# A change to a kernel

A Trainium2 kernel in raw Bass. Each change is traced through the code before it is run; then its result is given, and at the end why.

## The inputs

From the reference program:

~~~python
kernel_name = 'mk_seq_preln_d1_jaxref_r8_ceedd5'
_drawn_inputs = setup_inputs
def setup_inputs(seed: int=0):
    np.random.seed(seed)
    _w = jnp.asarray
    def _L0_attn_setup():
        import jax, jax.numpy as jnp
        import numpy as np
        DIM = 128
        HEADS = 16
        HEAD_DIM = 64
        WINDOW = 64
        key = jax.random.key(seed)
        ks = jax.random.split(key, 9)
        s = lambda fan_in: 1.0 / np.sqrt(fan_in)
        x = jax.random.normal(ks[0], (2, 256, DIM), dtype=jnp.float32)
        W1 = jax.random.uniform(ks[1], (DIM, DIM), jnp.float32, -s(DIM), s(DIM))
        b1 = jax.random.uniform(ks[2], (DIM,), jnp.float32, -s(DIM), s(DIM))
        W2 = jax.random.uniform(ks[3], (DIM, DIM), jnp.float32, -s(DIM), s(DIM))
        b2 = jax.random.uniform(ks[4], (DIM,), jnp.float32, -s(DIM), s(DIM))
        Wg = jax.random.uniform(ks[5], (3 * HEADS * HEAD_DIM, DIM), jnp.float32, -s(DIM), s(DIM))
        bg = jax.random.uniform(ks[6], (3 * HEADS * HEAD_DIM,), jnp.float32, -s(DIM), s(DIM))
        Wo = jax.random.uniform(ks[7], (DIM, HEADS * HEAD_DIM), jnp.float32, -s(HEADS * HEAD_DIM), s(HEADS * HEAD_DIM))
        bo = jax.random.uniform(ks[8], (DIM,), jnp.float32, -s(HEADS * HEAD_DIM), s(HEADS * HEAD_DIM))
        return {'x': x, 'W1': W1, 'b1': b1, 'W2': W2, 'b2': b2, 'Wg': Wg, 'bg': bg, 'Wo': Wo, 'bo': bo}
    _L0_attn_in = _L0_attn_setup()
    def _L0_ffn_setup():
        import jax, jax.numpy as jnp
        import numpy as np
        N_EMBD = 128
        N_STATE = 512
        key = jax.random.key(seed)
        k_x, k_w1, k_b1, k_w2, k_b2 = jax.random.split(key, 5)
        x = jax.random.normal(k_x, (4, 256, N_EMBD), dtype=jnp.float32)
        w1 = jax.random.normal(k_w1, (N_EMBD, N_STATE), dtype=jnp.float32) * (1.0 / np.sqrt(N_EMBD))
        b1 = jax.random.normal(k_b1, (N_STATE,), dtype=jnp.float32) * 0.02
        w2 = jax.random.normal(k_w2, (N_STATE, N_EMBD), dtype=jnp.float32) * (1.0 / np.sqrt(N_STATE))
        b2 = jax.random.normal(k_b2, (N_EMBD,), dtype=jnp.float32) * 0.02
        return {'x': x, 'w1': w1, 'b1': b1, 'w2': w2, 'b2': b2}
    _L0_ffn_in = _L0_ffn_setup()
    _d = {'L0_attn_x': _L0_attn_in['x'], 'L0_attn_W1': _L0_attn_in['W1'], 'L0_attn_b1': _L0_attn_in['b1'], 'L0_attn_W2': _L0_attn_in['W2'], 'L0_attn_b2': _L0_attn_in['b2'], 'L0_attn_Wg': _L0_attn_in['Wg'], 'L0_attn_bg': _L0_attn_in['bg'], 'L0_attn_Wo': _L0_attn_in['Wo'], 'L0_attn_bo': _L0_attn_in['bo'], 'L0_ffn_w1': _L0_ffn_in['w1'], 'L0_ffn_b1': _L0_ffn_in['b1'], 'L0_ffn_w2': _L0_ffn_in['w2'], 'L0_ffn_b2': _L0_ffn_in['b2']}
    _x0 = _d['L0_attn_x']
    _d['L0_attn_x'] = jax.random.normal(jax.random.fold_in(jax.random.key(seed), 1), (32, 256, 128), dtype=_x0.dtype)
    del _x0
    return _d
def setup_inputs(seed=0):
    import zlib
    import numpy as np
    out = dict(_drawn_inputs(seed))
    spreads = {}
    factors = {'L0_attn_W1': 8.0,
     'L0_attn_b1': 8.0,
     'L0_attn_W2': 3.973,
     'L0_attn_b2': 2.733,
     'L0_attn_bo': 8.197,
     'L0_ffn_b1': 5.085,
     'L0_ffn_b2': 3.33}
    for name, (base, spread) in spreads.items():
        noise = np.random.default_rng([zlib.crc32(name.encode()), seed]).standard_normal(out[name].shape)
        drawn = base * np.exp(spread * noise) if base else spread * noise
        out[name] = jnp.asarray(drawn.astype(out[name].dtype))
    for name, factor in factors.items():
        out[name] = (out[name] * factor).astype(out[name].dtype)
    return out
~~~

## The kernel

This version passes the check below. Parts that the changes do not touch are left out, as marked.

~~~python
from contextlib import ExitStack
import concourse.bass as bass
from concourse import mybir
F32 = mybir.dt.float32
F32R = mybir.dt.float32r
ACT = mybir.ActivationFunctionType
ALU = mybir.AluOpType
P = 128
BATCH, SEQ, DIM = 32, 256, 128
HEADS, HEAD_DIM, WINDOW = 16, 64, 64
HIDDEN = 512
PAIRS = HEADS // 2
GROUP = 2 * SEQ
BLOCKS = GROUP // P
GROUPS = BATCH * SEQ // GROUP
SLOTS = 2 * PAIRS
HCHUNKS = HIDDEN // P
SCALE = HEAD_DIM ** -0.5
EPS = 1e-5
MASKED = -3.0e38
KEYS = [min(SEQ, P * (i + 1) + WINDOW) for i in range(2)]
M_OFF = [0, KEYS[0]]
PT_FROM = P - WINDOW
B_QKV, B_1, B_2, B_O, B_F1, B_F2 = 0, 24, 25, 26, 27, 31
N_BIAS = 32
W_1, W_2, W_G, W_O, W_F1, W_F2 = 0, 128, 256, 3328, 4352, 4864
N_W = 5376
def preln_block(nc, x, w1t, w2t, wgt, wot, fw1, fw2, biases, out):
    ctx = ExitStack()
    with ctx:
        def sb(name, shape, dt=F32):
            return ctx.enter_context(nc.sbuf_tensor(name, shape, dt))
        def sem(name):
            return ctx.enter_context(nc.semaphore(name))
        x_all = sb("x_all", [P, GROUPS * BLOCKS * DIM])
        bias = sb("bias", [P, N_BIAS])
        neg_b1 = sb("neg_b1", [P, 1])
        w_hi = sb("w_hi", [P, N_W], F32R)
        w_lo = sb("w_lo", [P, N_W], F32R)
        work = sb("work", [P, 12 * 512])
        w_raw = work[:, 0:N_W]
        probs = work[:, 0:8 * 512].rearrange("p (r h c) -> p r h c", r=4, h=2)
        probs_t = work[:, 8 * 512:12 * 512].rearrange("p (r h c) -> p r h c", r=2, h=2)
        ident = sb("ident", [P, P])
# ... lines 45 to 53 left out
        z1 = sb("z1", [P, GROUP])
        e1 = sb("e1", [P, GROUP])
        s_hi = sb("s_hi", [P, GROUP], F32R)
        s_lo = sb("s_lo", [P, GROUP], F32R)
# ... lines 58 to 61 left out
        k_hi = sb("k_hi", [P, 2, 2, GROUP], F32R)
        k_lo = sb("k_lo", [P, 2, 2, GROUP], F32R)
        v = sb("v", [P, BLOCKS, HEADS * HEAD_DIM])
        o_hi = sb("o_hi", [P, PAIRS, GROUP], F32R)
        o_lo = sb("o_lo", [P, PAIRS, GROUP], F32R)
# ... lines 67 to 71 left out
        g_f32 = [z1, e1]
        bank = [ctx.enter_context(nc.psum_tensor(f"bank{i}", [P, 512], F32)) for i in range(8)]
# ... lines 74 to 77 left out
        misc = bank[7]
        x_in, x_rest_in, w12_in, wg_in, wof_in, bias_in = map(
            sem, ("x_in", "x_rest_in", "w12_in", "wg_in", "wof_in", "bias_in"))
        consts_ready = sem("consts_ready")
        zeros_ready = sem("zeros_ready")
        w_hi_ready = sem("w_hi_ready")
        w_ready = sem("w_ready")
        stats_done, mv_ready = sem("stats_done"), sem("mv_ready")
        rstd_step, rstd_ready, xn_ready = sem("rstd_step"), sem("rstd_ready"), sem("xn_ready")
        tx_done, xnt_hi_ready, xnt_ready = sem("tx_done"), sem("xnt_hi_ready"), sem("xnt_ready")
        m1_done, e1_ready, silu_step, s_ready = sem("m1_done"), sem("e1_ready"), sem("silu_step"), sem("s_ready")
        m2_done, h_hi_ready, h_ready = sem("m2_done"), sem("h_hi_ready"), sem("h_ready")
        q_done, q_hi_ready, q_ready = sem("q_done"), sem("q_hi_ready"), sem("q_ready")
        k_done, k_hi_ready, k_ready = sem("k_done"), sem("k_hi_ready"), sem("k_ready")
# ... lines 92 to 98 left out
        om_done, y_ready, ty_done, x1_ready = sem("om_done"), sem("y_ready"), sem("ty_done"), sem("x1_ready")
        f_stats, f_mv, f_rstd_step = sem("f_stats"), sem("f_mv"), sem("f_rstd_step")
        f_rstd, f_xn = sem("f_rstd"), sem("f_xn")
        f_tx, f_xnt_hi, f_xnt = sem("f_tx"), sem("f_xnt_hi"), sem("f_xnt")
        f_m1, f_gelu, f_g_hi, f_g = sem("f_m1"), sem("f_gelu"), sem("f_g_hi"), sem("f_g")
        f_m2, f_y, f_ty, f_out = sem("f_m2"), sem("f_y"), sem("f_ty"), sem("f_out")
        stored = sem("stored")
        dve_passed, pool_passed = sem("dve_passed"), sem("pool_passed")
        def split_product(eng, out_ap, w, a, first=True, last=True):
            eng.matmul(out_ap, w[0], a[0], start=first, stop=False)
            eng.matmul(out_ap, w[0], a[1], start=False, stop=False)
            return eng.matmul(out_ap, w[1], a[0], start=False, stop=last)
        def w_parts(at, n=P):
            return w_hi[:, at:at + n], w_lo[:, at:at + n]
        def x_group(it):
            return x_all[:, bass.ds(it * (BLOCKS * DIM), BLOCKS * DIM)]
# ... lines 115 to 119 left out
        def task_a(s):
            kind, pair = ("q", (s + 3) // 2) if s % 2 else ("k", (s + 2) // 2)
            return kind, pair // PAIRS, pair % PAIRS
        TASK_B = {0: ("v", 0, 2), 1: ("v", 0, 3), 3: ("om", -1, 0), 4: ("v", 0, 4), 5: ("v", 0, 5),
                  6: ("v", 0, 6), 7: ("v", 0, 7), 8: ("ty", -1, 0), 9: ("tx", 1, 0), 10: ("m1", 1, 0),
                  12: ("m2", 1, 0), 14: ("v", 1, 0), 15: ("v", 1, 1)}
        def present(task, first, last):
            return task is not None and not (first and task[1] < 0) and not (last and task[1] > 0)
        @block.sync
        def _(sp):
            sp.dma_start(x_all[:, 0:BLOCKS * DIM].rearrange("p (n d) -> p n d", d=DIM),
                         x_v[:, 0:BLOCKS, :]).then_inc(x_in, 16)
            sp.dma_start(w_raw[:, W_1:W_1 + P], w1t).then_inc(w12_in, 16)
            sp.dma_start(w_raw[:, W_2:W_2 + P], w2t).then_inc(w12_in, 16)
            sp.dma_start(bias[:, :], biases).then_inc(bias_in, 16)
            sp.dma_start(w_raw[:, W_G:W_O], wgt).then_inc(wg_in, 16)
            sp.dma_start(w_raw[:, W_O:W_F1], wot).then_inc(wof_in, 16)
            sp.dma_start(w_raw[:, W_F1:W_F2], fw1).then_inc(wof_in, 16)
            sp.dma_start(w_raw[:, W_F2:N_W], fw2).then_inc(wof_in, 16)
            sp.dma_start(x_all[:, BLOCKS * DIM:].rearrange("p (n d) -> p n d", d=DIM),
                         x_v[:, BLOCKS:, :]).then_inc(x_rest_in, 16)
            def store(c):
                sp.wait_ge(f_out, c + 1)
                sp.dma_start(out_v[:, bass.ds(c * BLOCKS, BLOCKS), :],
                             x_group(c).rearrange("p (n d) -> p n d", d=DIM)).then_inc(stored, 16)
            with sp.Fori(0, GROUPS) as c:
                store(c)
            sp.wait_ge(stored, 16 * GROUPS)
        @block.gpsimd
        def _(pool):
            pool.memset(ident[:, :], 0.0)
            pool.memset(minus_half[:, :], -0.5)
            pool.memset(mask[:, :], 0.0).then_inc(consts_ready, 1)
            pool.wait_ge(consts_ready, 1)
            pool.affine_select(out=ident[:, :], in_=ident[:, :], compare_op=ALU.not_equal, fill=1.0,
                               base=0, pattern=[[-1, P]], channel_multiplier=1)
# ... lines 156 to 160 left out
            last.then_inc(consts_ready, 1)
            def inverse_deviations(n, moments, step, ready):
                pool.wait_ge(moments, n + 1)
                pool.sem_inc(pool_passed, 1)
                pool.tensor_scalar(var_eps[:, :], mean_var[:, :, 1], EPS, 1.0, ALU.add,
                                   ALU.mult).then_inc(step, 1)
                pool.wait_ge(step, n + 1)
                pool.tensor_tensor(rstd[:, :], var_eps[:, :], minus_half[:, :], ALU.pow).then_inc(ready, 1)
            def normalise(g, s):
                pool.wait_ge(inv_ready, g + 1)
                pool.sem_inc(pool_passed, 1)
                for hd in range(2):
                    for i in range(2):
                        a = probs[:, s % 4, hd, SEQ * i:SEQ * i + KEYS[i]]
                        last = pool.tensor_scalar(a, a, inv_sum[:, s % 4, 2 * hd + i:2 * hd + i + 1], 1.0,
                                                  ALU.mult, ALU.mult)
                last.then_inc(norm_done, 1)
            def group(it, first=False, last=False):
                for s in range(SLOTS):
                    if not (first and s == 0):
                        normalise(it * SLOTS + s - 1, (s - 1) % SLOTS)
                    if s == 7 and not last:
                        inverse_deviations(it + 1, mv_ready, rstd_step, rstd_ready)
            inverse_deviations(0, mv_ready, rstd_step, rstd_ready)
            group(0, first=True)
            with pool.Fori(1, GROUPS - 1) as it:
                group(it)
            group(GROUPS - 1, last=True)
            normalise(GROUPS * SLOTS - 1, SLOTS - 1)
            with pool.Fori(0, GROUPS) as c:
                inverse_deviations(c, f_mv, f_rstd_step, f_rstd)
        @block.tensor
        def _(pe):
            def free(task):
                kind, it, i = task
                if kind in "qkv":
                    pe.wait_ge({"q": q_ready, "k": k_ready, "v": v_ready}[kind], it * 8 + i + 1)
                else:
                    pe.wait_ge({"tx": xnt_ready, "m1": s_ready, "m2": h_ready, "om": y_ready,
                                "ty": x1_ready}[kind], it + 1)
            def do(task):
                kind, it, i = task
                if kind == "tx":
                    pe.wait_ge(xn_ready, it + 1)
                    for b in range(BLOCKS):
                        last = pe.transpose(misc[:, b * P:(b + 1) * P], xn[:, b, :], ident[:, :])
                    last.then_inc(tx_done, 1)
                elif kind == "m1":
                    pe.wait_ge(xnt_ready, it + 1)
                    split_product(pe, misc[:, :], w_parts(W_1), (xnt_hi[:, :], xnt_lo[:, :])).then_inc(m1_done, 1)
                elif kind == "m2":
                    pe.wait_ge(s_ready, it + 1)
                    split_product(pe, misc[:, :], w_parts(W_2), (s_hi[:, :], s_lo[:, :])).then_inc(m2_done, 1)
                elif kind in "qk":
                    pe.wait_ge(h_ready, it + 1)
                    at = W_G + (kind == "k") * HEADS * HEAD_DIM + i * P
                    split_product(pe, qk_ps[:, :], w_parts(at), (h_hi[:, :], h_lo[:, :])).then_inc(
                        q_done if kind == "q" else k_done, 1)
                elif kind == "v":
                    pe.wait_ge(h_ready, it + 1)
                    b, at = i % 4, W_G + 2 * HEADS * HEAD_DIM + i // 4 * 512
                    cols = slice(b * P, (b + 1) * P)
                    split_product(pe, misc[:, :], (h_hi[:, cols], h_lo[:, cols]),
                                  w_parts(at, 512)).then_inc(v_done, 1)
                elif kind == "om":
                    pe.wait_ge(o_ready, (it + 1) * SLOTS)
                    for p in range(PAIRS):
                        last = split_product(pe, misc[:, :], w_parts(W_O + p * P), (o_hi[:, p, :], o_lo[:, p, :]),
                                             first=p == 0, last=p == PAIRS - 1)
                    last.then_inc(om_done, 1)
                elif kind == "ty":
                    pe.wait_ge(y_ready, it + 1)
                    for b in range(BLOCKS):
                        last = pe.transpose(misc[:, b * P:(b + 1) * P], y[:, b * P:(b + 1) * P], ident[:, :])
                    last.then_inc(ty_done, 1)
            def scores(it, s, first):
# ... lines 237 to 239 left out
                for i in range(2):
# ... lines 241 to 245 left out
                    split_product(pe, dst, (q_hi[:, p % 2, rows], q_lo[:, p % 2, rows]),
                                  (k_hi[:, p % 2, :, cols], k_lo[:, p % 2, :, cols])).then_inc(s_done, 1)
            def transposes(it, s, first):
                g = it * SLOTS + s
# ... lines 250 to 274 left out
            def group(it, first=False, last=False):
                prev_a, prev = ("q", it, 1), ("v", it, 1)
                for s in range(SLOTS):
                    scores(it, s, first)
                    kind, ahead, i = task_a(s)
                    if not (last and ahead):
                        free(prev_a)
                        prev_a = (kind, it + ahead, i)
                        do(prev_a)
                    before, same = (it, True) if s >= 2 else (it - 1, False)
                    if same or not first:
                        transposes(before, (s - 2) % SLOTS, first and same)
                    b_task = TASK_B.get(s)
                    if present(b_task, first, last) and b_task[0] == "om":
                        free(prev)
                        prev = (b_task[0], it + b_task[1], b_task[2])
                        do(prev)
                    before, same = (it, True) if s >= 3 else (it - 1, False)
                    if same or not first:
                        values(before, (s - 3) % SLOTS, first and same)
                    if present(b_task, first, last) and b_task[0] != "om":
                        free(prev)
                        prev = (b_task[0], it + b_task[1], b_task[2])
                        do(prev)
                return prev
            pe.wait_ge(consts_ready, 2)
            do(("tx", 0, 0))
            pe.wait_ge(w_ready, 1)
            do(("m1", 0, 0))
            do(("m2", 0, 0))
            pe.wait_ge(w_ready, 2)
            do(("q", 0, 0))
            free(("q", 0, 0))
            do(("k", 0, 0))
            do(("v", 0, 0))
            free(("k", 0, 0))
            do(("q", 0, 1))
            free(("v", 0, 0))
            do(("v", 0, 1))
            pe.wait_ge(w_ready, 3)
            pe.wait_ge(zeros_ready, 1)
            group(0, first=True)
            with pe.Fori(1, GROUPS - 1) as it:
                group(it)
            end = GROUPS - 1
            prev = group(end, last=True)
# ... lines 321 to 329 left out
            def f_transpose_x(c):
                pe.wait_ge(f_xn, c + 1)
                for b in range(BLOCKS):
                    last = pe.transpose(bank[0][:, b * P:(b + 1) * P], xn[:, b, :], ident[:, :])
                last.then_inc(f_tx, 1)
            def f_hidden(c, k):
                if k == 0:
                    pe.wait_ge(f_xnt, c + 1)
                split_product(pe, bank[1 + k][:, :], w_parts(W_F1 + k * P),
                              (xnt_hi[:, :], xnt_lo[:, :])).then_inc(f_m1, 1)
            def f_down(c, k):
                pe.wait_ge(f_g, c * HCHUNKS + k + 1)
                last = split_product(pe, bank[5][:, :], w_parts(W_F2 + k * P), (o_hi[:, k, :], o_lo[:, k, :]),
                                     first=k == 0, last=k == HCHUNKS - 1)
                if k == HCHUNKS - 1:
# ... lines 345 to 352 left out
            def chunk(c, first=False, last=False):
                if not last:
                    f_transpose_x(c + 1)
                if not first:
                    f_transpose_y(c - 1)
                for k in range(HCHUNKS):
                    f_down(c, k)
                    if not last:
                        f_hidden(c + 1, k)
# ... lines 362 to 371 left out
        def _(act):
# ... lines 373 to 383 left out
            def evacuate(task):
                kind, it, i = task
                if kind == "q":
                    act.wait_ge(q_done, it * 8 + i + 1)
                    identity(q_hi[:, i % 2, :], qk_ps[:, :], B_QKV + i).then_inc(q_hi_ready, 1)
                elif kind == "k":
                    act.wait_ge(k_done, it * 8 + i + 1)
                    for hd in range(2):
                        rows = slice(hd * HEAD_DIM, (hd + 1) * HEAD_DIM)
                        identity(k_hi[rows, i % 2, hd, :], qk_ps[rows, :], B_QKV + PAIRS + i, rows).then_inc(
                            k_hi_ready, 1)
                elif kind == "v":
                    act.wait_ge(v_done, it * 8 + i + 1)
                    act.copy(v[:, i % 4, i // 4 * 512:i // 4 * 512 + 512], misc[:, :]).then_inc(v_ready, 1)
                elif kind == "tx":
                    act.wait_ge(tx_done, it + 1)
                    act.copy(xnt_hi[:, :], misc[:, :]).then_inc(xnt_hi_ready, 1)
                elif kind == "m1":
                    act.wait_ge(m1_done, it + 1)
                    act.activation(e1[:, :], misc[:, :], ACT.Exp, bias=neg_b1[:, 0:1], scale=-1.0).then_inc(
                        e1_ready, 1)
                elif kind == "m2":
                    act.wait_ge(m2_done, it + 1)
                    identity(h_hi[:, :], misc[:, :], B_2).then_inc(h_hi_ready, 1)
                elif kind == "om":
                    act.wait_ge(om_done, it + 1)
                    identity(y[:, :], misc[:, :], B_O).then_inc(y_ready, 1)
            def probs_t_out(g, s, first):
                act.wait_ge(t_done, g * 2 + 1)
                if not (first and s < 2):
                    act.wait_ge(pv_done, g - 1)
                act.copy(probs_t[:, s % 2, 0, PT_FROM:], t_ps[0][:, PT_FROM:]).then_inc(pt_ready[0], 1)
            def values_out(g, s):
                act.wait_ge(pv_done, g + 1)
                p, b = s // 2, s % 2
                identity(o_hi[:, p, b * SEQ:(b + 1) * SEQ], pv_ps[s % 2][:, 0:SEQ], B_QKV + 2 * PAIRS + p).then_inc(
                    o_hi_ready, 1)
            def group(it, first=False, last=False):
                for s in range(SLOTS):
                    g = it * SLOTS + s
                    if not (first and s == 0):
                        exponentials(g - 1, (s - 1) % SLOTS, first)
                    kind, ahead, i = task_a(s)
                    if not (last and ahead):
                        evacuate((kind, it + ahead, i))
                    if not (first and s < 2):
                        probs_t_out(g - 2, (s - 2) % SLOTS, first)
                    b_task = TASK_B.get(s)
                    if present(b_task, first, last) and b_task[0] == "om":
                        evacuate((b_task[0], it + b_task[1], b_task[2]))
                    if not (first and s < 3):
                        values_out(g - 3, (s - 3) % SLOTS)
                    if present(b_task, first, last) and b_task[0] != "om":
                        evacuate((b_task[0], it + b_task[1], b_task[2]))
            act.wait_ge(bias_in, 16)
            evacuate(("tx", 0, 0))
            act.wait_ge(w_ready, 1)
            evacuate(("m1", 0, 0))
            evacuate(("m2", 0, 0))
            evacuate(("q", 0, 0))
            evacuate(("k", 0, 0))
            evacuate(("v", 0, 0))
            evacuate(("q", 0, 1))
            evacuate(("v", 0, 1))
            act.wait_ge(zeros_ready, 1)
            group(0, first=True)
            with act.Fori(1, GROUPS - 1) as it:
                group(it)
# ... lines 452 to 459 left out
            def f_xnt_out(c):
                act.wait_ge(f_tx, c + 1)
                act.copy(xnt_hi[:, :], bank[0][:, :]).then_inc(f_xnt_hi, 1)
            def f_gelu_out(c, k):
                n = c * HCHUNKS + k
                act.wait_ge(f_m1, n + 1)
                if not (isinstance(n, int) and n < 2):
                    act.wait_ge(f_g, n - 1)
                act.activation(g_f32[k % 2][:, :], bank[1 + k][:, :], ACT.Gelu,
                               bias=bias[:, B_F1 + k:B_F1 + k + 1]).then_inc(f_gelu, 1)
                act.wait_ge(f_gelu, n + 1)
                act.copy(o_hi[:, k, :], g_f32[k % 2][:, :]).then_inc(f_g_hi, 1)
            def f_y_out(c):
                act.wait_ge(f_m2, c + 1)
                identity(y[:, :], bank[5][:, :], B_F2).then_inc(f_y, 1)
            f_xnt_out(0)
            for k in range(HCHUNKS):
                f_gelu_out(0, k)
            with act.Fori(0, GROUPS - 1) as c:
                f_xnt_out(c + 1)
                for k in range(HCHUNKS):
                    f_gelu_out(c + 1, k)
                f_y_out(c)
            f_y_out(GROUPS - 1)
        @block.vector
        def _(dve):
            def low(dst, src, hi, col=None, rows=slice(0, P)):
                if col is None:
                    return dve.tensor_tensor(dst, src, hi.bitcast(F32), ALU.subtract)
                return dve.scalar_tensor_tensor(out=dst, in0=src, scalar=bias[rows, col:col + 1],
                                                in1=hi.bitcast(F32), op0=ALU.add, op1=ALU.subtract)
            def moments(it, n, step, ready):
                for b in range(BLOCKS):
                    last = dve.bn_stats(stats[:, b, :], x_block(it, b))
                last.then_inc(step, 1)
                dve.wait_ge(step, n + 1)
                dve.sem_inc(dve_passed, 1)
                for b in range(BLOCKS):
                    last = dve.bn_aggr(mean_var[:, b, :], stats[:, b, :])
                last.then_inc(ready, 1)
            def normal_x(it, n, rstd_done, ready):
                dve.wait_ge(rstd_done, n + 1)
                for b in range(BLOCKS):
                    last = dve.tensor_scalar(xn[:, b, :], x_block(it, b), mean_var[:, b, 0:1],
                                             rstd[:, b:b + 1], ALU.subtract, ALU.mult)
                last.then_inc(ready, 1)
            def row_maxima(g, s, first):
# ... lines 507 to 519 left out
                dve.tensor_scalar(neg_max[:, s % 4, :], row_max[:, s % 4, :], -SCALE, None,
                                  ALU.mult).then_inc(neg_ready, 1)
            def reciprocals(g, s):
                dve.wait_ge(exp_done, g + 1)
                dve.reciprocal(inv_sum[:, s % 4, :], row_sum[:, s % 4, :]).then_inc(inv_ready, 1)
            def evacuate(task):
                kind, it, i = task
                if kind == "q":
                    dve.wait_ge(q_hi_ready, it * 8 + i + 1)
                    low(q_lo[:, i % 2, :], qk_ps[:, :], q_hi[:, i % 2, :], B_QKV + i).then_inc(q_ready, 1)
                elif kind == "k":
                    for hd in range(2):
                        dve.wait_ge(k_hi_ready, it * 16 + 2 * i + hd + 1)
                        rows = slice(hd * HEAD_DIM, (hd + 1) * HEAD_DIM)
                        last = low(k_lo[rows, i % 2, hd, :], qk_ps[rows, :], k_hi[rows, i % 2, hd, :],
                                   B_QKV + PAIRS + i, rows)
                    last.then_inc(k_ready, 1)
                elif kind == "tx":
                    dve.wait_ge(xnt_hi_ready, it + 1)
                    low(xnt_lo[:, :], misc[:, :], xnt_hi[:, :]).then_inc(xnt_ready, 1)
                elif kind == "m1":
                    dve.wait_ge(e1_ready, it + 1)
                    dve.tensor_scalar(z1[:, :], misc[:, :], bias[:, B_1:B_1 + 1], None, ALU.add)
                    dve.tensor_scalar(e1[:, :], e1[:, :], 1.0, None, ALU.add).then_inc(silu_step, 1)
                    dve.wait_ge(silu_step, it * 4 + 1)
                    dve.reciprocal(e1[:, :], e1[:, :]).then_inc(silu_step, 1)
                    dve.wait_ge(silu_step, it * 4 + 2)
                    dve.tensor_tensor(z1[:, :], z1[:, :], e1[:, :], ALU.mult).then_inc(silu_step, 1)
                    dve.wait_ge(silu_step, it * 4 + 3)
                    dve.tensor_copy(s_hi[:, :], z1[:, :]).then_inc(silu_step, 1)
                    dve.wait_ge(silu_step, it * 4 + 4)
                    low(s_lo[:, :], z1[:, :], s_hi[:, :]).then_inc(s_ready, 1)
                elif kind == "m2":
                    dve.wait_ge(h_hi_ready, it + 1)
                    low(h_lo[:, :], misc[:, :], h_hi[:, :], B_2).then_inc(h_ready, 1)
                elif kind == "ty":
                    dve.wait_ge(ty_done, it + 1)
                    dve.tensor_tensor(x_group(it), misc[:, :], x_group(it), ALU.add).then_inc(x1_ready, 1)
            def probs_t_out(g, s, first):
                dve.wait_ge(t_done, g * 2 + 2)
                if not (first and s < 2):
                    dve.wait_ge(pv_done, g - 1)
                dve.tensor_copy(probs_t[:, s % 2, 1, PT_FROM:], t_ps[1][:, PT_FROM:]).then_inc(pt_ready[1], 1)
# ... lines 563 to 567 left out
            def group(it, first=False, last=False):
                for s in range(SLOTS):
                    g = it * SLOTS + s
                    row_maxima(g, s, first)
                    if not (first and s == 0):
                        reciprocals(g - 1, (s - 1) % SLOTS)
                    kind, ahead, i = task_a(s)
                    if not (last and ahead):
                        evacuate((kind, it + ahead, i))
                    if not (first and s < 2):
                        probs_t_out(g - 2, (s - 2) % SLOTS, first)
                    if not (first and s < 3):
                        values_out(g - 3, (s - 3) % SLOTS)
                    b_task = TASK_B.get(s)
                    if present(b_task, first, last):
                        evacuate((b_task[0], it + b_task[1], b_task[2]))
                    if s == 6 and not last:
                        if first:
                            dve.wait_ge(x_rest_in, 16)
                        moments(it + 1, it + 1, stats_done, mv_ready)
                    if s == 8 and not last:
                        normal_x(it + 1, it + 1, rstd_ready, xn_ready)
            def split_weights(a, b, n):
                dve.tensor_copy(w_hi[:, a:b], w_raw[:, a:b]).then_inc(w_hi_ready, 1)
                dve.wait_ge(w_hi_ready, n)
                low(w_lo[:, a:b], w_raw[:, a:b], w_hi[:, a:b]).then_inc(w_ready, 1)
            dve.wait_ge(x_in, 16)
            moments(0, 0, stats_done, mv_ready)
            normal_x(0, 0, rstd_ready, xn_ready)
            dve.wait_ge(bias_in, 16)
            dve.tensor_scalar(neg_b1[:, :], bias[:, B_1:B_1 + 1], -1.0, None, ALU.mult)
            dve.wait_ge(w12_in, 32)
            split_weights(W_1, W_G, 1)
            evacuate(("tx", 0, 0))
            dve.wait_ge(wg_in, 16)
            split_weights(W_G, W_O, 2)
            evacuate(("m1", 0, 0))
            evacuate(("m2", 0, 0))
            evacuate(("q", 0, 0))
            evacuate(("k", 0, 0))
            evacuate(("q", 0, 1))
            dve.wait_ge(wof_in, 48)
            split_weights(W_O, N_W, 3)
            for part in (k_hi, k_lo):
                dve.memset(part[HEAD_DIM:P, :, 0, :].bitcast(F32), 0.0)
                dve.memset(part[0:HEAD_DIM, :, 1, :].bitcast(F32), 0.0)
            dve.wait_ge(w_ready, 3)
            dve.memset(probs[:, :, :, KEYS[0]:SEQ], 0.0).then_inc(zeros_ready, 1)
            dve.wait_ge(consts_ready, 2)
            group(0, first=True)
            with dve.Fori(1, GROUPS - 1) as it:
# ... lines 619 to 626 left out
            evacuate(("ty", GROUPS - 1, 0))
            dve.wait_ge(x1_ready, GROUPS)
            def f_xnt_out(c):
                dve.wait_ge(f_xnt_hi, c + 1)
                low(xnt_lo[:, :], bank[0][:, :], xnt_hi[:, :]).then_inc(f_xnt, 1)
            def f_g_out(c, k):
                n = c * HCHUNKS + k
                dve.wait_ge(f_g_hi, n + 1)
                low(o_lo[:, k, :], g_f32[k % 2][:, :], o_hi[:, k, :]).then_inc(f_g, 1)
            def f_residual(c):
                dve.wait_ge(f_ty, c + 1)
                dve.tensor_tensor(x_group(c), bank[6][:, :], x_group(c), ALU.add).then_inc(f_out, 1)
            def f_moments(c):
                moments(c, c, f_stats, f_mv)
            f_moments(0)
            normal_x(0, 0, f_rstd, f_xn)
            dve.wait_ge(f_xn, 1)
            f_moments(1)
            f_xnt_out(0)
            normal_x(1, 1, f_rstd, f_xn)
            for k in range(HCHUNKS):
                f_g_out(0, k)
            def chunk(c, first=False, stats_ahead=True):
                f_xnt_out(c + 1)
                if not first:
                    f_residual(c - 1)
                f_g_out(c + 1, 0)
                if stats_ahead:
                    dve.wait_ge(f_xn, c + 2)
                    f_moments(c + 2)
                f_g_out(c + 1, 1)
                if stats_ahead:
                    normal_x(c + 2, c + 2, f_rstd, f_xn)
                for k in range(2, HCHUNKS):
                    f_g_out(c + 1, k)
            chunk(0, first=True)
            with dve.Fori(1, GROUPS - 2) as c:
# ... lines 664 to 667 left out
def kernel(**inputs):
# ... lines 669 to 689 left out
    args = [nc.dram_tensor(f"in_{k}", t.shape, _mybir.dt.from_np(t.dtype), kind="ExternalInput").ap()
            for k, t in arrays.items()]
    out = nc.dram_tensor("out_0", (n, dim), F32, kind="ExternalOutput").ap()
# ... lines 693 to 696 left out
~~~

## The check

Each version is built for the chip and then run in the instruction-level simulator with its race detector on. The run must end, and the outputs must be finite and agree with the reference within bounds. A version can fail by a data race, a semaphore race, a deadlock, NaN or inf, wrong values, a read of memory that it has not written, or a refusal by the build. The simulator fills memory that was never written with NaN and refuses most reads of bytes that still belong to an earlier tile. The race detector takes semaphore waits and drains, with what follows from them, as order. Queue order serves between TensorE's matmuls and transposes, except in the row-tile case below; on another engine it does not order a compute instruction's write after an earlier compute instruction's read, whatever the distance. It also counts as data races, when nothing orders them, two engines on one PSUM bank and 32-partition quadrant, reads included; two matmuls from different row tiles of one tiling mode into one bank and quadrant; and two Pool instructions in which different Q7 cores both read or both write the same 16 partitions, the cores being counted from each operand's start partition. A wait on an engine's compute instruction covers its earlier compute instructions. Most reads of SBUF or PSUM bytes last written under another tensor's name are refused, padding included.

## Change 1, to the kernel above

~~~diff
--- before.py
+++ after.py
@@ -23,7 +23,7 @@
 PT_FROM = P - WINDOW
 B_QKV, B_1, B_2, B_O, B_F1, B_F2 = 0, 24, 25, 26, 27, 31
 N_BIAS = 32
-W_1, W_2, W_G, W_O, W_F1, W_F2 = 0, 128, 256, 3328, 4352, 4864
+W_1, W_2, W_G, W_V, W_O, W_F1, W_F2 = 0, 128, 256, 2304, 3328, 4352, 4864
 N_W = 5376
 def preln_block(nc, x, w1t, w2t, wgt, wot, fw1, fw2, biases, out):
     ctx = ExitStack()
@@ -38,7 +38,8 @@
         w_hi = sb("w_hi", [P, N_W], F32R)
         w_lo = sb("w_lo", [P, N_W], F32R)
         work = sb("work", [P, 12 * 512])
-        w_raw = work[:, 0:N_W]
+        w_raw = work[:, 0:W_O]
+        late_raw = sb("late_raw", [P, N_W - W_O])
         probs = work[:, 0:8 * 512].rearrange("p (r h c) -> p r h c", r=4, h=2)
         probs_t = work[:, 8 * 512:12 * 512].rearrange("p (r h c) -> p r h c", r=2, h=2)
         ident = sb("ident", [P, P])
@@ -80,12 +81,14 @@
             sem, ("x_in", "x_rest_in", "w12_in", "wg_in", "wof_in", "bias_in"))
         consts_ready = sem("consts_ready")
         zeros_ready = sem("zeros_ready")
-        w_hi_ready = sem("w_hi_ready")
-        w_ready = sem("w_ready")
+        w12_hi_ready, w12_ready = sem("w12_hi_ready"), sem("w12_ready")
+        wg_hi_ready, wg_ready = sem("wg_hi_ready"), sem("wg_ready")
+        wof_hi_ready, wof_ready = sem("wof_hi_ready"), sem("wof_ready")
         stats_done, mv_ready = sem("stats_done"), sem("mv_ready")
         rstd_step, rstd_ready, xn_ready = sem("rstd_step"), sem("rstd_ready"), sem("xn_ready")
         tx_done, xnt_hi_ready, xnt_ready = sem("tx_done"), sem("xnt_hi_ready"), sem("xnt_ready")
-        m1_done, e1_ready, silu_step, s_ready = sem("m1_done"), sem("e1_ready"), sem("silu_step"), sem("s_ready")
+        m1_done, e1_ready, z1_ready = sem("m1_done"), sem("e1_ready"), sem("z1_ready")
+        silu_step, s_ready = sem("silu_step"), sem("s_ready")
         m2_done, h_hi_ready, h_ready = sem("m2_done"), sem("h_hi_ready"), sem("h_ready")
         q_done, q_hi_ready, q_ready = sem("q_done"), sem("q_hi_ready"), sem("q_ready")
         k_done, k_hi_ready, k_ready = sem("k_done"), sem("k_hi_ready"), sem("k_ready")
@@ -100,7 +103,8 @@
         f_stats, f_mv, f_rstd_step = sem("f_stats"), sem("f_mv"), sem("f_rstd_step")
         f_rstd, f_xn = sem("f_rstd"), sem("f_xn")
         f_tx, f_xnt_hi, f_xnt = sem("f_tx"), sem("f_xnt_hi"), sem("f_xnt")
-        f_m1, f_gelu, f_g_hi, f_g = sem("f_m1"), sem("f_gelu"), sem("f_g_hi"), sem("f_g")
+        f_m1, f_gelu_done, f_g_hi, f_g = sem("f_m1"), sem("f_gelu_done"), sem("f_g_hi"), sem("f_g")
+        f_g_pool_hi, f_g_pool = sem("f_g_pool_hi"), sem("f_g_pool")
         f_m2, f_y, f_ty, f_out = sem("f_m2"), sem("f_y"), sem("f_ty"), sem("f_out")
         stored = sem("stored")
         dve_passed, pool_passed = sem("dve_passed"), sem("pool_passed")
@@ -120,9 +124,12 @@
         def task_a(s):
             kind, pair = ("q", (s + 3) // 2) if s % 2 else ("k", (s + 2) // 2)
             return kind, pair // PAIRS, pair % PAIRS
-        TASK_B = {0: ("v", 0, 2), 1: ("v", 0, 3), 3: ("om", -1, 0), 4: ("v", 0, 4), 5: ("v", 0, 5),
-                  6: ("v", 0, 6), 7: ("v", 0, 7), 8: ("ty", -1, 0), 9: ("tx", 1, 0), 10: ("m1", 1, 0),
+        TASK_B = {0: ("v", 0, 2), 1: ("v", 0, 3), 2: ("v", 0, 4), 3: ("om", -1, 0), 4: ("v", 0, 5),
+                  5: ("v", 0, 6), 6: ("v", 0, 7), 7: ("tx", 1, 0), 8: ("m1", 1, 0), 9: ("ty", -1, 0),
                   12: ("m2", 1, 0), 14: ("v", 1, 0), 15: ("v", 1, 1)}
+        MOMENTS_AT, DEVIATIONS_AT, NORMAL_AT = 4, 5, 6
+        SILU_AT = {8: ("start",), 9: ("reciprocal 0",), 10: ("reciprocal 1", "reciprocal 2"),
+                   11: ("reciprocal 3", "product"), 12: ("parts",)}
         def present(task, first, last):
             return task is not None and not (first and task[1] < 0) and not (last and task[1] > 0)
         @block.sync
@@ -133,9 +140,9 @@
             sp.dma_start(w_raw[:, W_2:W_2 + P], w2t).then_inc(w12_in, 16)
             sp.dma_start(bias[:, :], biases).then_inc(bias_in, 16)
             sp.dma_start(w_raw[:, W_G:W_O], wgt).then_inc(wg_in, 16)
-            sp.dma_start(w_raw[:, W_O:W_F1], wot).then_inc(wof_in, 16)
-            sp.dma_start(w_raw[:, W_F1:W_F2], fw1).then_inc(wof_in, 16)
-            sp.dma_start(w_raw[:, W_F2:N_W], fw2).then_inc(wof_in, 16)
+            sp.dma_start(late_raw[:, 0:W_F1 - W_O], wot).then_inc(wof_in, 16)
+            sp.dma_start(late_raw[:, W_F1 - W_O:W_F2 - W_O], fw1).then_inc(wof_in, 16)
+            sp.dma_start(late_raw[:, W_F2 - W_O:N_W - W_O], fw2).then_inc(wof_in, 16)
             sp.dma_start(x_all[:, BLOCKS * DIM:].rearrange("p (n d) -> p n d", d=DIM),
                          x_v[:, BLOCKS:, :]).then_inc(x_rest_in, 16)
             def store(c):
@@ -179,16 +186,45 @@
                 for s in range(SLOTS):
                     if not (first and s == 0):
                         normalise(it * SLOTS + s - 1, (s - 1) % SLOTS)
-                    if s == 7 and not last:
+                    if s == DEVIATIONS_AT and not last:
                         inverse_deviations(it + 1, mv_ready, rstd_step, rstd_ready)
             inverse_deviations(0, mv_ready, rstd_step, rstd_ready)
+            pool.memset(k_hi[:, :, :, :].bitcast(F32), 0.0)
+            pool.memset(k_lo[:, :, :, :].bitcast(F32), 0.0).then_inc(zeros_ready, 1)
+            for n, (a, b) in enumerate(((W_G, W_V), (W_V, W_O))):
+                pool.wait_ge(wg_hi_ready, n + 1)
+                pool.tensor_tensor(w_lo[:, a:b], w_raw[:, a:b], w_hi[:, a:b].bitcast(F32),
+                                   ALU.subtract).then_inc(wg_ready, 1)
+            pool.wait_ge(wg_ready, 2)
+            pool.wait_ge(w12_ready, 1)
+            pool.memset(probs[:, :, :, KEYS[0]:SEQ], 0.0).then_inc(zeros_ready, 1)
+            pool.wait_ge(wof_in, 48)
+            pool.tensor_scalar(w_hi[:, W_O:N_W], late_raw[:, :], 1.0, 1.0, ALU.mult,
+                               ALU.mult).then_inc(wof_hi_ready, 1)
+            pool.wait_ge(wof_hi_ready, 1)
+            pool.tensor_tensor(w_lo[:, W_O:N_W], late_raw[:, :], w_hi[:, W_O:N_W].bitcast(F32),
+                               ALU.subtract).then_inc(wof_ready, 1)
             group(0, first=True)
             with pool.Fori(1, GROUPS - 1) as it:
                 group(it)
             group(GROUPS - 1, last=True)
             normalise(GROUPS * SLOTS - 1, SLOTS - 1)
-            with pool.Fori(0, GROUPS) as c:
+            def f_g_parts(c):
+                k = HCHUNKS - 1
+                pool.wait_ge(f_gelu_done, (c + 1) * HCHUNKS)
+                pool.sem_inc(pool_passed, 1)
+                pool.tensor_scalar(o_hi[:, k, :], g_f32[k % 2][:, :], 1.0, 1.0, ALU.mult,
+                                   ALU.mult).then_inc(f_g_pool_hi, 1)
+                pool.wait_ge(f_g_pool_hi, c + 1)
+                pool.tensor_tensor(o_lo[:, k, :], g_f32[k % 2][:, :], o_hi[:, k, :].bitcast(F32),
+                                   ALU.subtract).then_inc(f_g_pool, 1)
+            inverse_deviations(0, f_mv, f_rstd_step, f_rstd)
+            inverse_deviations(1, f_mv, f_rstd_step, f_rstd)
+            f_g_parts(0)
+            with pool.Fori(2, GROUPS) as c:
                 inverse_deviations(c, f_mv, f_rstd_step, f_rstd)
+                f_g_parts(c - 1)
+            f_g_parts(GROUPS - 1)
         @block.tensor
         def _(pe):
             def free(task):
@@ -196,7 +232,7 @@
                 if kind in "qkv":
                     pe.wait_ge({"q": q_ready, "k": k_ready, "v": v_ready}[kind], it * 8 + i + 1)
                 else:
-                    pe.wait_ge({"tx": xnt_ready, "m1": s_ready, "m2": h_ready, "om": y_ready,
+                    pe.wait_ge({"tx": xnt_ready, "m1": z1_ready, "m2": h_ready, "om": y_ready,
                                 "ty": x1_ready}[kind], it + 1)
             def do(task):
                 kind, it, i = task
@@ -218,7 +254,7 @@
                         q_done if kind == "q" else k_done, 1)
                 elif kind == "v":
                     pe.wait_ge(h_ready, it + 1)
-                    b, at = i % 4, W_G + 2 * HEADS * HEAD_DIM + i // 4 * 512
+                    b, at = i % 4, W_V + i // 4 * 512
                     cols = slice(b * P, (b + 1) * P)
                     split_product(pe, misc[:, :], (h_hi[:, cols], h_lo[:, cols]),
                                   w_parts(at, 512)).then_inc(v_done, 1)
@@ -299,21 +335,22 @@
                 return prev
             pe.wait_ge(consts_ready, 2)
             do(("tx", 0, 0))
-            pe.wait_ge(w_ready, 1)
+            pe.wait_ge(w12_ready, 1)
             do(("m1", 0, 0))
             do(("m2", 0, 0))
-            pe.wait_ge(w_ready, 2)
+            pe.wait_ge(wg_ready, 1)
             do(("q", 0, 0))
             free(("q", 0, 0))
             do(("k", 0, 0))
+            pe.wait_ge(wg_ready, 2)
             do(("v", 0, 0))
             free(("k", 0, 0))
             do(("q", 0, 1))
             free(("v", 0, 0))
             do(("v", 0, 1))
-            pe.wait_ge(w_ready, 3)
             pe.wait_ge(zeros_ready, 1)
             group(0, first=True)
+            pe.wait_ge(wof_ready, 1)
             with pe.Fori(1, GROUPS - 1) as it:
                 group(it)
             end = GROUPS - 1
@@ -338,7 +375,10 @@
                 split_product(pe, bank[1 + k][:, :], w_parts(W_F1 + k * P),
                               (xnt_hi[:, :], xnt_lo[:, :])).then_inc(f_m1, 1)
             def f_down(c, k):
-                pe.wait_ge(f_g, c * HCHUNKS + k + 1)
+                if k == HCHUNKS - 1:
+                    pe.wait_ge(f_g_pool, c + 1)
+                else:
+                    pe.wait_ge(f_g, c * 3 + k + 1)
                 last = split_product(pe, bank[5][:, :], w_parts(W_F2 + k * P), (o_hi[:, k, :], o_lo[:, k, :]),
                                      first=k == 0, last=k == HCHUNKS - 1)
                 if k == HCHUNKS - 1:
@@ -437,15 +477,18 @@
                         evacuate((b_task[0], it + b_task[1], b_task[2]))
             act.wait_ge(bias_in, 16)
             evacuate(("tx", 0, 0))
-            act.wait_ge(w_ready, 1)
+            act.wait_ge(wg_in, 16)
+            for a, b in ((W_G, W_V), (W_V, W_O)):
+                act.copy(w_hi[:, a:b], w_raw[:, a:b]).then_inc(wg_hi_ready, 1)
+            act.wait_ge(w12_ready, 1)
             evacuate(("m1", 0, 0))
             evacuate(("m2", 0, 0))
             evacuate(("q", 0, 0))
+            act.wait_ge(zeros_ready, 1)
             evacuate(("k", 0, 0))
             evacuate(("v", 0, 0))
             evacuate(("q", 0, 1))
             evacuate(("v", 0, 1))
-            act.wait_ge(zeros_ready, 1)
             group(0, first=True)
             with act.Fori(1, GROUPS - 1) as it:
                 group(it)
@@ -460,25 +503,34 @@
             def f_xnt_out(c):
                 act.wait_ge(f_tx, c + 1)
                 act.copy(xnt_hi[:, :], bank[0][:, :]).then_inc(f_xnt_hi, 1)
-            def f_gelu_out(c, k):
-                n = c * HCHUNKS + k
-                act.wait_ge(f_m1, n + 1)
-                if not (isinstance(n, int) and n < 2):
-                    act.wait_ge(f_g, n - 1)
+            def f_gelu(c, k):
+                act.wait_ge(f_m1, c * HCHUNKS + k + 1)
+                if not (isinstance(c, int) and c == 0):
+                    if k == 1:
+                        act.wait_ge(f_g_pool, c)
+                if k >= 2:
+                    act.wait_ge(f_g, c * 3 + k - 1)
                 act.activation(g_f32[k % 2][:, :], bank[1 + k][:, :], ACT.Gelu,
-                               bias=bias[:, B_F1 + k:B_F1 + k + 1]).then_inc(f_gelu, 1)
-                act.wait_ge(f_gelu, n + 1)
+                               bias=bias[:, B_F1 + k:B_F1 + k + 1]).then_inc(f_gelu_done, 1)
+            def f_g_high(c, k):
+                act.wait_ge(f_gelu_done, c * HCHUNKS + k + 1)
                 act.copy(o_hi[:, k, :], g_f32[k % 2][:, :]).then_inc(f_g_hi, 1)
+            def f_hidden_out(c):
+                f_gelu(c, 0)
+                f_gelu(c, 1)
+                f_g_high(c, 0)
+                f_g_high(c, 1)
+                f_gelu(c, 2)
+                f_gelu(c, 3)
+                f_g_high(c, 2)
             def f_y_out(c):
                 act.wait_ge(f_m2, c + 1)
                 identity(y[:, :], bank[5][:, :], B_F2).then_inc(f_y, 1)
             f_xnt_out(0)
-            for k in range(HCHUNKS):
-                f_gelu_out(0, k)
+            f_hidden_out(0)
             with act.Fori(0, GROUPS - 1) as c:
                 f_xnt_out(c + 1)
-                for k in range(HCHUNKS):
-                    f_gelu_out(c + 1, k)
+                f_hidden_out(c + 1)
                 f_y_out(c)
             f_y_out(GROUPS - 1)
         @block.vector
@@ -537,24 +589,34 @@
                 elif kind == "tx":
                     dve.wait_ge(xnt_hi_ready, it + 1)
                     low(xnt_lo[:, :], misc[:, :], xnt_hi[:, :]).then_inc(xnt_ready, 1)
-                elif kind == "m1":
-                    dve.wait_ge(e1_ready, it + 1)
-                    dve.tensor_scalar(z1[:, :], misc[:, :], bias[:, B_1:B_1 + 1], None, ALU.add)
-                    dve.tensor_scalar(e1[:, :], e1[:, :], 1.0, None, ALU.add).then_inc(silu_step, 1)
-                    dve.wait_ge(silu_step, it * 4 + 1)
-                    dve.reciprocal(e1[:, :], e1[:, :]).then_inc(silu_step, 1)
-                    dve.wait_ge(silu_step, it * 4 + 2)
-                    dve.tensor_tensor(z1[:, :], z1[:, :], e1[:, :], ALU.mult).then_inc(silu_step, 1)
-                    dve.wait_ge(silu_step, it * 4 + 3)
-                    dve.tensor_copy(s_hi[:, :], z1[:, :]).then_inc(silu_step, 1)
-                    dve.wait_ge(silu_step, it * 4 + 4)
-                    low(s_lo[:, :], z1[:, :], s_hi[:, :]).then_inc(s_ready, 1)
                 elif kind == "m2":
                     dve.wait_ge(h_hi_ready, it + 1)
                     low(h_lo[:, :], misc[:, :], h_hi[:, :], B_2).then_inc(h_ready, 1)
                 elif kind == "ty":
                     dve.wait_ge(ty_done, it + 1)
                     dve.tensor_tensor(x_group(it), misc[:, :], x_group(it), ALU.add).then_inc(x1_ready, 1)
+            def silu(it, step):
+                if step == "start":
+                    dve.wait_ge(e1_ready, it + 1)
+                    dve.tensor_scalar(z1[:, :], misc[:, :], bias[:, B_1:B_1 + 1], None,
+                                      ALU.add).then_inc(z1_ready, 1)
+                    dve.tensor_scalar(e1[:, :], e1[:, :], 1.0, None, ALU.add).then_inc(silu_step, 1)
+                elif step == "product":
+                    dve.wait_ge(silu_step, it * 4 + 2)
+                    dve.tensor_tensor(z1[:, :], z1[:, :], e1[:, :], ALU.mult).then_inc(silu_step, 1)
+                elif step == "parts":
+                    dve.wait_ge(silu_step, it * 4 + 3)
+                    dve.tensor_copy(s_hi[:, :], z1[:, :]).then_inc(silu_step, 1)
+                    dve.wait_ge(silu_step, it * 4 + 4)
+                    low(s_lo[:, :], z1[:, :], s_hi[:, :]).then_inc(s_ready, 1)
+                else:
+                    n = int(step[-1])
+                    a = e1[:, n * P:(n + 1) * P]
+                    if n == 0:
+                        dve.wait_ge(silu_step, it * 4 + 1)
+                    last = dve.reciprocal(a, a)
+                    if n == BLOCKS - 1:
+                        last.then_inc(silu_step, 1)
             def probs_t_out(g, s, first):
                 dve.wait_ge(t_done, g * 2 + 2)
                 if not (first and s < 2):
@@ -574,6 +636,9 @@
                     kind, ahead, i = task_a(s)
                     if not (last and ahead):
                         evacuate((kind, it + ahead, i))
+                    silu_early = "parts" in SILU_AT.get(s, ())
+                    if silu_early and not last:
+                        silu(it + 1, "parts")
                     if not (first and s < 2):
                         probs_t_out(g - 2, (s - 2) % SLOTS, first)
                     if not (first and s < 3):
@@ -581,38 +646,33 @@
                     b_task = TASK_B.get(s)
                     if present(b_task, first, last):
                         evacuate((b_task[0], it + b_task[1], b_task[2]))
-                    if s == 6 and not last:
+                    if s == MOMENTS_AT and not last:
                         if first:
                             dve.wait_ge(x_rest_in, 16)
                         moments(it + 1, it + 1, stats_done, mv_ready)
-                    if s == 8 and not last:
+                    if s == NORMAL_AT and not last:
                         normal_x(it + 1, it + 1, rstd_ready, xn_ready)
-            def split_weights(a, b, n):
-                dve.tensor_copy(w_hi[:, a:b], w_raw[:, a:b]).then_inc(w_hi_ready, 1)
-                dve.wait_ge(w_hi_ready, n)
-                low(w_lo[:, a:b], w_raw[:, a:b], w_hi[:, a:b]).then_inc(w_ready, 1)
+                    if not last and not silu_early:
+                        for step in SILU_AT.get(s, ()):
+                            silu(it + 1, step)
             dve.wait_ge(x_in, 16)
             moments(0, 0, stats_done, mv_ready)
             normal_x(0, 0, rstd_ready, xn_ready)
             dve.wait_ge(bias_in, 16)
             dve.tensor_scalar(neg_b1[:, :], bias[:, B_1:B_1 + 1], -1.0, None, ALU.mult)
             dve.wait_ge(w12_in, 32)
-            split_weights(W_1, W_G, 1)
+            dve.tensor_copy(w_hi[:, W_1:W_G], w_raw[:, W_1:W_G]).then_inc(w12_hi_ready, 1)
+            dve.wait_ge(w12_hi_ready, 1)
+            low(w_lo[:, W_1:W_G], w_raw[:, W_1:W_G], w_hi[:, W_1:W_G]).then_inc(w12_ready, 1)
             evacuate(("tx", 0, 0))
-            dve.wait_ge(wg_in, 16)
-            split_weights(W_G, W_O, 2)
-            evacuate(("m1", 0, 0))
+            for step in ("start", "reciprocal 0", "reciprocal 1", "reciprocal 2", "reciprocal 3",
+                         "product", "parts"):
+                silu(0, step)
             evacuate(("m2", 0, 0))
             evacuate(("q", 0, 0))
             evacuate(("k", 0, 0))
             evacuate(("q", 0, 1))
-            dve.wait_ge(wof_in, 48)
-            split_weights(W_O, N_W, 3)
-            for part in (k_hi, k_lo):
-                dve.memset(part[HEAD_DIM:P, :, 0, :].bitcast(F32), 0.0)
-                dve.memset(part[0:HEAD_DIM, :, 1, :].bitcast(F32), 0.0)
-            dve.wait_ge(w_ready, 3)
-            dve.memset(probs[:, :, :, KEYS[0]:SEQ], 0.0).then_inc(zeros_ready, 1)
+            dve.wait_ge(zeros_ready, 2)
             dve.wait_ge(consts_ready, 2)
             group(0, first=True)
             with dve.Fori(1, GROUPS - 1) as it:
@@ -630,8 +690,7 @@
                 dve.wait_ge(f_xnt_hi, c + 1)
                 low(xnt_lo[:, :], bank[0][:, :], xnt_hi[:, :]).then_inc(f_xnt, 1)
             def f_g_out(c, k):
-                n = c * HCHUNKS + k
-                dve.wait_ge(f_g_hi, n + 1)
+                dve.wait_ge(f_g_hi, c * 3 + k + 1)
                 low(o_lo[:, k, :], g_f32[k % 2][:, :], o_hi[:, k, :]).then_inc(f_g, 1)
             def f_residual(c):
                 dve.wait_ge(f_ty, c + 1)
@@ -644,20 +703,18 @@
             f_moments(1)
             f_xnt_out(0)
             normal_x(1, 1, f_rstd, f_xn)
-            for k in range(HCHUNKS):
+            for k in range(HCHUNKS - 1):
                 f_g_out(0, k)
             def chunk(c, first=False, stats_ahead=True):
+                if stats_ahead:
+                    f_moments(c + 2)
                 f_xnt_out(c + 1)
                 if not first:
                     f_residual(c - 1)
                 f_g_out(c + 1, 0)
                 if stats_ahead:
-                    dve.wait_ge(f_xn, c + 2)
-                    f_moments(c + 2)
-                f_g_out(c + 1, 1)
-                if stats_ahead:
                     normal_x(c + 2, c + 2, f_rstd, f_xn)
-                for k in range(2, HCHUNKS):
+                for k in range(1, HCHUNKS - 1):
                     f_g_out(c + 1, k)
             chunk(0, first=True)
             with dve.Fori(1, GROUPS - 2) as c:
~~~

### Trace

1. Hunks in order.
- `W_V = 2304` added.
- `w_raw` shrinks to `work[:, 0:3328]`; new `late_raw` [128, 2048] fp32.
- `w_ready`/`w_hi_ready` split into w12/wg/wof pairs; `z1_ready`, `f_gelu_done`, `f_g_pool_hi`, `f_g_pool` added.
- `TASK_B` reordered (bank 7); moments, deviations, normal at s = 4, 5, 6; `SILU_AT`.
- SP: wot, fw1, fw2 go to `late_raw`.
- Pool: k memsets, wg low parts, `probs` memset, late weight split, `f_g_parts`.
- PE: `free` of m1 on `z1_ready`; prologue waits; `f_down` waits.
- ACT: wg high copies; `f_gelu`, `f_g_high`, `f_hidden_out`.
- DVE: `silu` in steps; `split_weights` and memsets removed; `f_g_out` counts by 3; `chunk` reordered, `dve.wait_ge(f_xn, c + 2)` removed.

2. Constants. 256 + 2·16·64 = 2304 = `W_V`. `late_raw` slices 0:1024, 1024:1536, 1536:2048 match 3328, 4352, 4864, 5376. The SP DMA writes them and Pool reads after `wof_in` 48. Growth is 8 KiB; the total cannot be formed, allocations being left out.

3. Pool operands. All are SBUF, start at partition 0 and cover 128 partitions, so each Q7 core stays on its own 16. The memsets use an F32 view. Pool now writes float32r outputs (`w_lo`, `w_hi`, `o_hi`, `o_lo`); whether the builder accepts that, the Trainium skill does not say. This stays an open build risk.

4. Prologue order. ACT copies after `wg_in` 16; Pool waits `wg_hi_ready` 1, 2; PE waits `wg_ready` 1 for q, k and 2 for v. The `probs` memset overwrites `w_raw` bytes: Pool waits `wg_ready` 2 (its own reads, and through them ACT's) and `w12_ready` 1 (DVE's). ACT writes `k_hi` after `zeros_ready` 1, which covers both memsets; DVE's `k_lo` write follows `k_hi_ready`. DVE waits `zeros_ready` 2 before `group(0)`. ACT's writes of `probs` sit in `exponentials`, left out; `neg_ready` from DVE would carry the order. `om` is absent in group 0, so `wof_ready` after it is early enough. `probs_t` begins at 4096, beyond `w_raw`. No cycle: ACT's copies wait on DMA only.

5. Bank 7 chain. PE frees each previous task: v1→v2→v3→v4→om→v5→v6→v7→tx→m1→ty→m2→v→v. v is written and evacuated in index order, so counts it·8+i+1 agree. m1's last bank read is the `z1` add, which increments `z1_ready` after `e1_ready`. In group 0, ty is absent and m2 frees m1: `z1_ready` ≥ 2, met at s = 8. In the last group `prev` ends as ty (v7, then ty at s = 9). When later halves of `v` are last read lies in `values`, left out; v4 moved from s = 4 to s = 2, ahead of `values(it-1, 15)`? In PE's slot 2, `values(before, 15)` is issued before `do(v4)`, and matmuls complete in program order, so `v_done` covers it.

6. Silu. `silu_step` gets start, reciprocal 3, product, copy: 4 per group, waits it·4+1..4 agree. Reciprocals 1 to 3 follow the wait made at n = 0. "parts" at s = 12 comes before DVE's `evacuate(m2)`, so PE's `s_ready` wait is met. `xn` written at s = 6: the previous tx was covered through `xnt_hi_ready`. No fault here.

7. FFN counts. `f_g_hi` and `f_g` get 3 per chunk, `f_gelu_done` 4, `f_g_pool` 1. `f_gelu(c,2)` writes `z1` after `f_g` ≥ 3c+1 = `f_g_out(c,0)`; `f_gelu(c,3)` writes `e1` after 3c+2. `f_gelu(c,1)` waits `f_g_pool` ≥ c for Pool's reads of `e1`.

8. Does `f_gelu(c,0)` wait for the last reader of `z1`? That reader is DVE `f_g_out(c-1,2)`, and `f_gelu` has no `f_g` wait for k = 0. It waits `f_m1` ≥ 4c+1, from `f_hidden(c,0)`, which waits `f_xnt` ≥ c+1, from DVE `f_xnt_out(c)`. For c = 1 the prologue runs `f_g_out(0,0..2)`, then `chunk(0)` runs `f_xnt_out(1)`. A wait on that instruction covers the earlier DVE ones. For c = 2 and later chunks the order inside `chunk` is the same. Closed through PE.

9. `o_hi[:, k]` reuse. PE issues `f_down(c,k)` before `f_hidden(c+1,k)`; ACT's `f_m1` wait and Pool's `f_gelu_done` ≥ 4(c+2) carry it. Deadlock check: Pool runs deviations(c), then `f_g_parts(c-1)`. DVE `normal_x(c+2)` needs deviations(c+2), which comes after `f_g_parts(c)`, needing gelu(c,3), needing `f_g_out(c,1)` from the previous chunk. No cycle.

10. The removed `dve.wait_ge(f_xn, c + 2)`. `moments` writes `stats` with `bn_stats`, waits `step`, then writes `mean_var`. Earlier reads: `stats` by `bn_aggr` of moments(c+1), `mean_var` by `normal_x(c+1)` and Pool.
- `stats`: `normal_x(c+1)` waited `f_rstd`, from Pool, which waited `f_mv` ≥ c+2. So `bn_aggr(c+1)` is covered before `bn_stats(c+2)`.
- `mean_var` against `normal_x(c+1)`: `dve.wait_ge(step, n + 1)` waits on the last `bn_stats(c+2)`, issued after `normal_x(c+1)`; it covers earlier DVE instructions. Closed.
- Pool's read of `mean_var` precedes `f_rstd` ≥ c+2, already waited.

11. `xn` and `rstd`. `normal_x(c+2)` writes `xn` after `f_xnt_out(c+1)`, which follows PE's transpose of c+1 through `f_xnt_hi`. Pool writes `rstd(c+2)` after `f_mv` ≥ c+3, from a `bn_aggr` issued after `normal_x(c+1)`. `var_eps` rewrite after the previous `pow`: `f_mv` follows `normal_x`, which waited `f_rstd`. The same chain holds for moments(1) through `f_xn` 1, and in attention.

12. `x_group` in attention. Moments(it+1) at s = 4 and normal at s = 6 touch group it+1; ty writes it-1. Disjoint. Pool's deviations at s = 5 come after `normalise(s-1=4)`, which needs DVE `reciprocals(4)` at DVE s = 5, before normal at s = 6. DVE slot 6 work before `normal_x` needs transposes(4), hence normalise(4): available.

13. ACT neighbours. `f_gelu(c,2)` overwrites `z1` read by `f_g_high(c,0)`; the `f_g` wait passes through `f_g_hi`. `f_gelu(c+1,0)` against `f_g_high(c,2)`: covered by step 8's chain. `f_y_out(c)` follows `f_hidden_out(c+1)`; PE's `f_down(c,3)` itself waits only on `f_g_parts(c)`. Bank 5: `f_down(c+1,0)` against ACT's read in `f_y_out(c)`. `f_down(c+1,0)` waits `f_g` from `f_g_out(c+1,0)`, earlier than that read, but `f_transpose_y(c)` precedes it on PE; that function is left out and must wait `f_y` to read `y`. First FFN `z1`/`o_hi` use follows `x1_ready` through `f_xn`.

14. Weighing. No printed line shows a certain fault. The riskiest new access is `f_gelu(c,0)` writing `z1`, closed by `pe.wait_ge(f_xnt, c + 1)`. Remaining risks are the float32r outputs on Pool or space at build, then an order inside the omitted functions. The forecast is a pass.

Verdict before the run: it passes the check (chance of passing: 62 in 100).

### Result

The version passed the check.

## Why change 1 passed

A near version failed with a data race:

~~~text
RaceCondition: Serialization hazard (Pool instruction with Q7 core 4 writing SBUF partitions 64-79 then Pool instruction with Q7 core 0 writing SBUF partitions 64-79): the earlier instruction is Pool instruction #13 and engine Pool is only synchronized with Pool instructions through #12 when the current instruction issues; two Q7 cores both reading, or both writing, the same 16 SBUF partitions at the same time can corrupt data and hang the Pool engine (seen on trn2 hardware). Make the Pool engine wait for the earlier instruction's completion before it issues the current one.
Earlier instruction:
[cut]
~~~

From that version to this one:

~~~diff
--- before.py
+++ after.py
@@ -190,8 +190,6 @@
                         inverse_deviations(it + 1, mv_ready, rstd_step, rstd_ready)
             inverse_deviations(0, mv_ready, rstd_step, rstd_ready)
-            for part in (k_hi, k_lo):
-                pool.memset(part[HEAD_DIM:P, :, 0, :].bitcast(F32), 0.0)
-                last = pool.memset(part[0:HEAD_DIM, :, 1, :].bitcast(F32), 0.0)
-            last.then_inc(zeros_ready, 1)
+            pool.memset(k_hi[:, :, :, :].bitcast(F32), 0.0)
+            pool.memset(k_lo[:, :, :, :].bitcast(F32), 0.0).then_inc(zeros_ready, 1)
             for n, (a, b) in enumerate(((W_G, W_V), (W_V, W_O))):
                 pool.wait_ge(wg_hi_ready, n + 1)
@@ -487,4 +485,5 @@
             evacuate(("m2", 0, 0))
             evacuate(("q", 0, 0))
+            act.wait_ge(zeros_ready, 1)
             evacuate(("k", 0, 0))
             evacuate(("v", 0, 0))
~~~

The easiest place to break was the zeroing of `k_hi` and `k_lo`, moved from DVE to Pool. The near version kept the old slices, `part[HEAD_DIM:P, :, 0, :]` and `part[0:HEAD_DIM, :, 1, :]`, with no wait before or between the memsets.

The rule comes from the check's text and the message: Q7 cores are counted from the operand's start partition, and two Pool instructions in which different cores write the same 16 partitions need a wait for the earlier one's completion, or an explicit drain, between them. The slice starting at partition 64 puts core 0 on partitions 64-79. A Pool instruction starting at 0 over 128 partitions puts core 4 there (4·16 = 64). That is the message's pair. The earlier instruction, #13, is likely the `pow` into `rstd` that ends `inverse_deviations(0, ...)`, whose `rstd_ready` Pool never waits on; the message is cut there. The hazard is real on trn2. In the original kernel these slices ran on DVE, which has no such cores.

This version uses `pool.memset(k_hi[:, :, :, :].bitcast(F32), 0.0)`: start 0, 128 partitions, so every core keeps its own 16. The whole-tile memset also covers the blocks that `evacuate(("k", 0, 0))` writes, and `act.wait_ge(zeros_ready, 1)` orders them; DVE's `k_lo` write follows through `k_hi_ready`. The order also holds without that wait (not run): `k_done` follows `pe.wait_ge(wg_ready, 1)`, and the Pool instruction that increments `wg_ready` is issued after both memsets, so a wait on it covers them.

The trace in hindsight. The forecast was right. Step 3 decided it (Pool operands "start at partition 0 and cover 128 partitions"). Step 12 holds: in DVE slot 6, `probs_t_out(g - 2, ...)` is slot 4. Step 4 is false in one clause, "ACT's copies wait on DMA only": they also stand behind `evacuate(("tx", 0, 0))`, which waits on `tx_done`. There is still no cycle, since that chain needs from Pool only `consts_ready` and `rstd_ready`, both issued before Pool waits on `wg_hi_ready`. Steps 4 (`exponentials`), 5 (`values`) and 13 (`f_transpose_y` waiting on `f_y`) rested on left-out lines; step 2 could not form the space total. The result settles the build doubts over float32r outputs on Pool and space, and shows no race in the omitted functions in the simulator; it settles nothing about the chip.

To carry over. When partition-sliced instructions move onto Pool, count the Q7 cores from each operand's start partition and compare with the other Pool instructions, near or far, that no wait for the earlier one's completion and no explicit drain separates from them. When a memset widens to a whole tile, check that every other writer of that tile waits for it.
